# A change to a kernel

A Trainium2 kernel in raw Bass. Each change is traced through the code before it is run; then its result is given, and at the end why.

## The inputs

From the reference program:

~~~python
kernel_name = 'mk_early_fusion_embed_d1_tok_img768_r4_630dcc'
~~~

The reference program's inputs, by name, type and shape:

~~~text
x: float32 [16, 3, 128, 128]
x_txt: int32 [16, 128]
L0_tok_ln_weight: float32 [3840]
L0_tok_ln_bias: float32 [3840]
L0_tok_proj_weight: float32 [192, 3840]
L0_tok_proj_bias: float32 [192]
L0_txt_wte: float32 [50257, 192]
L0_txt_W_proj: float32 [512, 192]
L0_txt_ln_w: float32 [192]
L0_txt_ln_b: float32 [192]
L0_txt_W_val: float32 [512, 192]
L0_txt_W_out: float32 [192, 512]
L0_txt_trace0: float32 [8, 64, 64]
L0_attn_qkv_w: float32 [576, 192]
L0_attn_proj_w: float32 [192, 192]
L0_attn_proj_b: float32 [192]
L0_attn_rand_matrix: float32 [12, 16, 32]
L0_ffn_weight_t: int8 [192, 192]
L0_ffn_bias: float32 [192]
~~~

## The kernel

This version passes the check below. Parts that the changes do not touch are left out, as marked.

~~~python
from contextlib import ExitStack
import concourse.bass as bass
from concourse import mybir
ALU = mybir.AluOpType
ACT = mybir.ActivationFunctionType
AX = mybir.AxisListType
F32 = mybir.dt.float32
BF16 = mybir.dt.bfloat16
I32 = mybir.dt.int32
I8 = mybir.dt.int8
B, CH, IMG = 16, 3, 128
PATCH = 16
NW = IMG // PATCH
WIN = PATCH + 2
ROWS = CH * WIN
PIX = ROWS * WIN
PCH = -(-PIX // 128)
PK = PATCH * PATCH * 5 * CH
SEQ = 128
SPB = 8
TT = SEQ // SPB
D = 192
DA, DB = 128, D - 128
NHT, DT = 8, 64
HT = NHT * DT
NH, DH, M = 12, 16, 32
G = 3
HG = NH // G
GD, GM = HG * DH, HG * M
GO = GD + HG
NP = NW * NW
KB = PK // 8
ZB = PATCH // 2 * CH * WIN
TOK = NP + SEQ
PAIRS = B // 2
PT = 2 * TOK
EPS = 1e-5
ATT_EPS = 1e-12
ACT_SCALE = 0.02
EFF_SCALE = 0.02 * 0.01
LR, DECAY = 0.1, 0.99
MAGIC = 1.5 * 2.0 ** 23
def early_fusion_embed(nc, x, x_txt, ln_weight, ln_bias, proj_weight, proj_bias, wte, W_proj, ln_w, ln_b,
                       W_val, W_out, trace0, qkv_w, att_proj_w, att_proj_b, rand_matrix, ffn_w, ffn_b, out):
    with ExitStack() as ctx:
        def sb(name, shape, dt=F32):
            return ctx.enter_context(nc.sbuf_tensor(name, shape, dt))
        def sem(name):
            return ctx.enter_context(nc.semaphore(name))
        bank = [ctx.enter_context(nc.psum_tensor(f"bank{i}", [128, 512], F32)) for i in range(8)]
        ident = sb("ident", [128, 128])
        identb = sb("identb", [128, 128], BF16)
        ones = sb("ones", [128, 128])
        half = sb("half", [128, 16])
        kdiag = sb("kdiag", [GD, HG, M])
        edge = sb("edge", [128, B])
        inner = sb("inner", [128, 1])
        wqk = sb("wqk", [128, G, D])
        wv_a, wv_b = sb("wv_a", [DA, D]), sb("wv_b", [DB, D])
        wo_a, wo_b = sb("wo_a", [DA, D]), sb("wo_b", [DB, D])
        wqkT_a, wqkT_b = sb("wqkT_a", [DA, G * 128]), sb("wqkT_b", [DB, G * 128])
        wvoT_a, wvoT_b = sb("wvoT_a", [DA, 2 * D]), sb("wvoT_b", [DB + 1, 2 * D])
        headmask = sb("headmask", [128, GD])
        bdq, bdk = sb("bdq", [128, G, GM]), sb("bdk", [128, G, GM])
        ffn8_a, ffn8_b = sb("ffn8_a", [DA, D // 4], I32), sb("ffn8_b", [DB, D // 4], I32)
        ffnw_a, ffnw_b = sb("ffnw_a", [DA, D], BF16), sb("ffnw_b", [DB, D], BF16)
        fbias = sb("fbias", [128, D])
        norm = sb("norm", [128, 2, PK // 128])
        norm3 = sb("norm3", [128, 3, 2, PK // 128], BF16)
        sel = sb("sel", [6, 3, 128], BF16)
        junk = sb("junk", [128, PIX])
# ... lines 72 to 75 left out
        H = rows[:, 0:PAIRS * 3 * D].rearrange("p (t d) -> p t d", d=D)
# ... lines 77 to 93 left out
        mult = sb("mult", [128, PIX])
# ... lines 95 to 104 left out
        at = [0]
        def cut(parts, cols):
            lo = at[0]
            at[0] += cols
            return arena[0:parts, lo:at[0]]
        pw_a, pw_b = cut(DA, PK), cut(128, PK // 2)
        xc = cut(128, 2 * PCH * 128).rearrange("p (w n) -> p w n", w=2)
        xsq = cut(128, PIX)
        nrow = arena[0:6, at[0]:at[0] + PK // 2].bitcast(BF16)
# ... lines 114 to 116 left out
        U = cut(128, 4 * D).rearrange("p (j d) -> p j d", j=4)
        assert 2 * PCH * 128 >= PK // 2
        HP = arena[:, 14400 - NW * D:14400].rearrange("p (w d) -> p w d", w=NW)
        assert at[0] <= 14400 - NW * D
        at[0] = 0
# ... lines 122 to 142 left out
        ld = {n: sem(f"ld_{n}") for n in loads}
        ldpwa = [sem(f"ld_pwa{k}") for k in range(4)]
        ldx = [sem(f"ld_x{h}") for h in range(NW)]
        ldtok = [sem(f"ld_tok{t}") for t in range(TT + 2)]
        idx_zeroed, xp_zeroed, tr0_zeroed, bd_zeroed = sem("idx_zeroed"), sem("xp_zeroed"), sem("tr0_zeroed"), sem("bd_zeroed")
        dve_done, pool_done = sem("dve_done"), sem("pool_done")
        ident_ready, kdiag_ready, half_ready = sem("ident_ready"), sem("kdiag_ready"), sem("half_ready")
        ones_ready, edge_ready = sem("ones_ready"), sem("edge_ready")
        bd_ready, ffnw_ready, wp_ready, wf_ready, dg_ready = (
            sem("bd_ready"), sem("ffnw_ready"), sem("wp_ready"), sem("wf_ready"), sem("dg_ready"))
        norm3_ready = sem("norm3_ready")
        sel_ready, bc_mm, bc_read = sem("sel_ready"), sem("bc_mm"), sem("bc_read")
# ... lines 155 to 160 left out
        xc_ready, xsq_ready, pv_ready, pr_ready = sem("xc_ready"), sem("xsq_ready"), sem("pv_ready"), sem("pr_ready")
# ... lines 162 to 184 left out
        SHIFT = [(0, 0), (0, -1), (0, 1), (-1, 0), (1, 0)]
        def window(t4, dy, dx, rows=PATCH):
            return t4[:, :, 1 + dy:1 + dy + rows, 1 + dx:1 + dx + PATCH]
        def rows_of(col, t):
            lo = (SEQ, 0, 2 * SEQ)[t]
            return col[:, lo:lo + 128]
# ... lines 191 to 205 left out
        EARLY = list(batches())
        NE = len(EARLY)
        LATE = [([(wf_a[:, (4 * k + j) * 128:(4 * k + j + 1) * 128], j * DA) for j in range(4)],
# ... lines 209 to 211 left out
        TEXT_AT = {3: (0, 1), 5: (2, 3), 7: (4, 5, 6, 7)}
        def steps(eng, step):
            step(0, (True, False, False))
            step(1, (True, True, False))
            with eng.Fori(2, PAIRS, 1) as s:
                step(s, (True, True, True))
            step(PAIRS, (False, True, True))
            step(PAIRS + 1, (False, False, True))
        def wait_apart(eng, semaphore, count):
            eng.wait_ge(semaphore, count)
            eng.sem_inc(passed, 1)
        def freed(s, on, what):
            if not on[2]:
                return s + 1
            before = 3 * s - 4 if on[1] else 3 * s - 5
            order = ["proj", "v", "ffn"] if on[0] else ["proj", "ffn"]
            return before + order.index(what) + 1
        def freed6(s, on, what):
            if not on[2]:
                return s + 1
            return (2 * s - 2 if on[1] else 2 * s - 3) + ("proj", "v").index(what) + 1
        block = ctx.enter_context(nc.Block())
        @block.sync
        def _(sp):
            sp.dma_start(idx[:, 0:TT], x_txt.rearrange("b (s t) -> (b s) t", t=TT)).then_inc(ld["idx"], 16)
            sp.wait_ge(idx_zeroed, 1)
            sp.dma_start(idx[0:127, TT:TT + 2],
                         x_txt.rearrange("b (s t) -> (b s) t", t=TT)[1:128, 0:2]).then_inc(ld["idx2"], 16)
            for k in range(4):
                sl = slice(k * PK // 4, (k + 1) * PK // 4)
                sp.dma_start(pw_a[:, sl], proj_weight[0:DA, sl]).then_inc(ldpwa[k], 16)
            for k in range(2):
                sp.dma_start(pw_b[64 * k:64 * k + 64, :],
                             proj_weight[DA:D, k * PK // 2:(k + 1) * PK // 2]).then_inc(ld["pwb"], 16)
            sp.wait_ge(xp_zeroed, 4)
            for h in range(NW):
                y0, y1 = max(PATCH * h - 1, 0), min(PATCH * (h + 1) + 1, IMG)
                r0 = y0 - (PATCH * h - 1)
                for c in range(CH):
                    sp.dma_start(xp4[h * B:(h + 1) * B, c, r0:r0 + y1 - y0, 1:1 + IMG],
                                 x[:, c, y0:y1, :]).then_inc(ldx[h], 16)
            for b in range(B):
                if b == 0:
                    sp.wait_ge(hp_ready, NW)
                lo = (b % 2) * NP
                sp.dma_start(H[lo:lo + NP, 3 * (b // 2), :],
                             HP[b::B, :, :]).then_inc(regrouped[b // 2], 16)
            def step(s, on):
                if on[2]:
                    p = s - 2
                    sp.wait_ge(rows_freed, freed(s, on, "ffn"))
                    sp.dma_start(out[bass.ds(2 * p, 2), 0:NP, :],
                                 H[:, bass.ds(3 * p, 1), :].rearrange("p t d -> p (t d)")).then_inc(stored, 16)
                    sp.dma_start(out[bass.ds(2 * p, 2), NP:TOK, :].rearrange("b n d -> n b d"),
                                 H[:, bass.ds(3 * p + 1, 2), :]).then_inc(stored, 16)
            steps(sp, step)
            sp.wait_ge(stored, 32 * PAIRS)
        @block.scalar
        def _(act):
            act.dma_start(norm[:, 0, :], ln_weight.rearrange("(p k) -> p k", p=128)).then_inc(ld["norm"], 16)
            act.dma_start(norm[:, 1, :], ln_bias.rearrange("(p k) -> p k", p=128)).then_inc(ld["norm"], 16)
            act.dma_start(lnwt[:, :], ln_w.rearrange("(a k) -> a k", a=1).broadcast_to([128, D])).then_inc(ld["lnt"], 16)
            act.dma_start(lnbt[:, :], ln_b.rearrange("(a k) -> a k", a=1).broadcast_to([128, D])).then_inc(ld["lnt"], 16)
            act.dma_start(wp[:, :, 0:D], W_proj.rearrange("(j p) d -> p j d", p=128)).then_inc(ld["wp"], 16)
            act.wait_ge(norm3_ready, 3)
            for a in range(2):
                for q in range(3):
                    act.dma_start(nrow[3 * a + q:3 * a + q + 1, :],
                                  norm3[64 * a:64 * a + 64, q, :, :].rearrange("p v k -> p (v k)")).then_inc(ld["nrow"], 16)
            act.dma_start(wval[:, :, :], W_val.rearrange("(j p) d -> p j d", p=128)).then_inc(ld["wval"], 16)
            act.dma_start(wout_a[:, :], W_out[0:DA, :]).then_inc(ld["wout"], 16)
            act.dma_start(wout_b[:, :], W_out[DA:D, :]).then_inc(ld["wout"], 16)
            act.wait_ge(tr0_zeroed, 1)
            for e in range(2):
                act.dma_start(tr0[e * DT:(e + 1) * DT, :, e * DT:(e + 1) * DT],
                              trace0.rearrange("(j e) p q -> e p j q", e=2)[e]).then_inc(ld["tr0"], 16)
            for k in range(2):
                act.dma_start(wqk[k * GD:(k + 1) * GD, :, :],
                              qkv_w[k * D:(k + 1) * D, :].rearrange("(g p) d -> p g d", p=GD)).then_inc(ld["wqk"], 16)
            act.dma_start(wv_a[:, :], qkv_w[2 * D:2 * D + DA, :]).then_inc(ld["wv"], 16)
            act.dma_start(wv_b[:, :], qkv_w[2 * D + DA:3 * D, :]).then_inc(ld["wv"], 16)
            act.dma_start(wo_a[:, :], att_proj_w[0:DA, :]).then_inc(ld["wo"], 16)
            act.dma_start(wo_b[:, :], att_proj_w[DA:D, :]).then_inc(ld["wo"], 16)
            act.dma_start(pb_a[:, :], proj_bias[0:DA].rearrange("(k a) -> k a", a=1)).then_inc(ld["pb"], 16)
            act.dma_start(pb_b[:, :], proj_bias[DA:D].rearrange("(k a) -> k a", a=1)).then_inc(ld["pb"], 16)
            act.wait_ge(bd_zeroed, 2)
            for t, lo in ((bdq, 0), (bdk, GD)):
                for h in range(HG):
                    act.dma_start(t[lo + h * DH:lo + (h + 1) * DH, :, h * M:(h + 1) * M],
                                  rand_matrix.rearrange("(g h) d m -> h d g m", h=HG)[h]).then_inc(ld["rand"], 16)
            act.dma_start(ffn8_a[:, :], ffn_w[0:DA, :]).then_inc(ld["ffnw"], 16)
            act.dma_start(ffn8_b[:, :], ffn_w[DA:D, :]).then_inc(ld["ffnw"], 16)
            act.dma_start(fbias[:, :], ffn_b.rearrange("(a k) -> a k", a=1).broadcast_to([128, D])).then_inc(ld["fbias"], 16)
            act.dma_start(wvoT_b[DB:DB + 1, D:2 * D], att_proj_b.rearrange("(a k) -> a k", a=1)).then_inc(ld["aob"], 16)
            for n, (what, src, dst) in enumerate(EARLY):
# ... lines 307 to 321 left out
            def chain_copy(n, pairs):
                act.wait_ge(chain_mm, n)
                for dst, src in pairs:
                    ins = nc.scalar.copy(dst, src)
                ins.then_inc(chain_ready, 1)
# ... lines 327 to 330 left out
            for n, (src, dst) in enumerate(LATE[0:3]):
                act.wait_ge(wt_mm, NE + n + 1)
                nc.scalar.copy(dst, bank[(0, 1, 4, 6)[n]][:, :].rearrange("p (j d) -> p j d", d=dst.shape[2])).then_inc(wt_evac, 1)
            def patch_squares(w):
                act.wait_ge(xc_ready, w + 1)
                if w >= 1:
                    act.wait_ge(pv_ready, w)
                nc.scalar.activation(xsq, xc[:, w % 2, 0:PIX], ACT.Square).then_inc(xsq_ready, 1)
            def patch_evac(w):
                for k in range(2):
                    act.wait_ge(px_mm, 2 * w + k + 1)
                    if w >= 2 and k == 0:
                        act.wait_ge(pm_mm, w - 1)
                    nc.scalar.copy(xcT[:, w % 2, 4 * k:4 * k + 4, :].rearrange("p c n -> p (c n)"),
                                   bank[6 + k][:, :]).then_inc(px_evac, 1)
# ... lines 346 to 357 left out
            def step(s, on):
# ... lines 359 to 377 left out
                if on[0]:
                    for g in range(G):
                        act.wait_ge(qk_mm, 3 * s + g + 1)
                        z = bank[4 + g % 2]
                        nc.scalar.activation(Sq[GD:128, g, :], z[0:GD, 0:PT], ACT.Square)
                        nc.scalar.copy(Sq[0:GD, g, :], z[0:GD, 0:PT]).then_inc(q_split, 1)
                    for g in range(G):
                        act.wait_ge(k_copied, 3 * s + g + 1)
                        nc.scalar.activation(Sk[0:GD, g, :], Sk[GD:128, g, :], ACT.Square).then_inc(k_squared, 1)
                    act.wait_ge(v_mm, s + 1)
                    nc.scalar.copy(va[:, 0:2, :, 0:GD],
# ... lines 389 to 398 left out
        def _(pool):
            chain = [0]
            def link(ins):
                chain[0] += 1
                ins.then_inc(pool_done, 1)
                pool.wait_ge(pool_done, chain[0])
            nc.gpsimd.memset(idx[:, TT:TT + 2], 0).then_inc(idx_zeroed, 1)
            link(nc.gpsimd.memset(ident[:, :], 0.0))
            nc.gpsimd.affine_select(out=ident[:, :], in_=ident[:, :], compare_op=ALU.not_equal, fill=1.0, base=0,
                                    pattern=[[-1, 128]], channel_multiplier=1).then_inc(ident_ready, 1)
            link(nc.gpsimd.memset(sel[:, :, :], 1.0))
            flat = sel[:, :, :].rearrange("p a n -> p (a n)")
            nc.gpsimd.affine_select(out=flat[:, 0:192], in_=flat[:, 0:192], compare_op=ALU.is_ge, fill=0.0, base=2,
                                    pattern=[[0, 192]], channel_multiplier=-1).then_inc(sel_ready, 1)
            nc.gpsimd.affine_select(out=flat[:, 192:384], in_=flat[:, 192:384], compare_op=ALU.is_ge, fill=0.0, base=-3,
                                    pattern=[[0, 192]], channel_multiplier=1).then_inc(sel_ready, 1)
            for t in range(TT + 2):
                if t == 0:
                    pool.wait_ge(ld["idx"], 16)
                if t == TT:
                    pool.wait_ge(ld["idx2"], 16)
                pool.indirect_dma_start(tok[:, t, :], None, wte,
                                        bass.IndirectOffsetOnAxis(idx[:, t:t + 1], 0)).then_inc(ldtok[t], 16)
            nc.gpsimd.memset(half[:, :], -0.5).then_inc(half_ready, 1)
            link(nc.gpsimd.memset(kdiag[:, :, :], -0.125))
            link(nc.gpsimd.affine_select(out=kdiag[:, :, :], in_=kdiag[:, :, :], compare_op=ALU.is_ge, fill=0.0,
                                         base=0, pattern=[[-DH, HG], [0, M]], channel_multiplier=1))
            nc.gpsimd.affine_select(out=kdiag[:, :, :], in_=kdiag[:, :, :], compare_op=ALU.is_ge, fill=0.0,
                                    base=DH - 1, pattern=[[DH, HG], [0, M]],
                                    channel_multiplier=-1).then_inc(kdiag_ready, 1)
            link(nc.gpsimd.memset(edge[:, :], 1.0))
            nc.gpsimd.affine_select(out=edge[:, :], in_=edge[:, :], compare_op=ALU.not_equal, fill=0.0,
                                    base=-(SPB - 1), pattern=[[-SPB, B]], channel_multiplier=1).then_inc(edge_ready, 1)
            nc.gpsimd.memset(xc[:, :, PIX:PCH * 128], 0.0).then_inc(xc_padded, 1)
            pool.wait_ge(half_ready, 1)
            for g in range(TT // 4):
                pool.wait_ge(ts_ready, 4 * g + 4)
                sl = slice(4 * g, 4 * g + 4)
                link(nc.gpsimd.tensor_scalar(tve[:, sl], tmv[:, sl, 1], EPS, None, ALU.add))
                nc.gpsimd.tensor_tensor(trs[:, sl], tve[:, sl], half[:, 0:4], ALU.pow).then_inc(tr_ready, 1)
            link(nc.gpsimd.memset(mult[:, :], 0.0))
            for n, (dy, dx) in enumerate(SHIFT):
                v = window(mult4, dy, dx)
                ins = nc.gpsimd.tensor_scalar(v, v, 1.0, None, ALU.add)
                if n < 4:
                    link(ins)
            ins.then_inc(mult_ready, 1)
            for w in range(NW):
                pool.wait_ge(pv_ready, w + 1)
                link(nc.gpsimd.tensor_scalar(pve[:, w:w + 1], pvar[:, w:w + 1], EPS, None, ALU.add))
                nc.gpsimd.tensor_tensor(prs[:, w:w + 1], pve[:, w:w + 1], half[:, 0:1], ALU.pow).then_inc(pr_ready, 1)
            pool.wait_ge(ld["fbias"], 16)
            fb3 = fbias[:, :].rearrange("p (a d) -> p a d", a=1).broadcast_to([128, 3, D])
            def step(s, on):
                if on[0]:
                    wait_apart(pool, ln1_mv, s + 1)
                    nc.gpsimd.tensor_scalar(ve1, mv1[:, :, 1], EPS, None, ALU.add).then_inc(ln1_ve, 1)
                    pool.wait_ge(ln1_ve, s + 1)
                    nc.gpsimd.tensor_tensor(rs1, ve1, half[:, 0:3], ALU.pow).then_inc(ln1_rstd, 1)
                if on[2]:
                    wait_apart(pool, ln2_mv, s - 1)
                    nc.gpsimd.tensor_scalar(ve2, mv2[:, :, 1], EPS, None, ALU.add).then_inc(ln2_ve, 1)
                    pool.wait_ge(ln2_ve, s - 1)
                    nc.gpsimd.tensor_tensor(rs2, ve2, half[:, 0:3], ALU.pow).then_inc(ln2_rstd, 1)
                    nc.gpsimd.tensor_tensor(hb, H[:, bass.ds(3 * (s - 2), 3), :], fb3, ALU.add).then_inc(hb_ready, 1)
            steps(pool, step)
        @block.vector
        def _(dve):
            chain = [0]
            def link(ins):
                chain[0] += 1
                ins.then_inc(dve_done, 1)
                dve.wait_ge(dve_done, chain[0])
            nc.vector.memset(xp[:, :, 0:1], 0.0).then_inc(xp_zeroed, 1)
            nc.vector.memset(xp[:, :, IMG + 1:IMG + 2], 0.0).then_inc(xp_zeroed, 1)
            nc.vector.memset(xp4[0:B, :, 0, 1:1 + IMG], 0.0).then_inc(xp_zeroed, 1)
            nc.vector.memset(xp4[96:128, :, WIN - 1, 1:1 + IMG], 0.0).then_inc(xp_zeroed, 1)
            dve.wait_ge(ld["norm"], 32)
            for q in range(3):
                nc.vector.tensor_copy(norm3[:, q], norm[:, :, :]).then_inc(norm3_ready, 1)
                dve.wait_ge(norm3_ready, q + 1)
                if q < 2:
                    link(nc.vector.tensor_tensor(norm[:, :, :], norm[:, :, :], norm3[:, q], ALU.subtract))
            nc.vector.memset(tr0[:, :, :], 0.0).then_inc(tr0_zeroed, 1)
            nc.vector.memset(bdq[:, :, :], 0.0).then_inc(bd_zeroed, 1)
            nc.vector.memset(bdk[:, :, :], 0.0).then_inc(bd_zeroed, 1)
            nc.vector.memset(xh[:, :, D:D + 1], 1.0).then_inc(xh_set, 1)
            nc.vector.memset(xhT_a[:, :, 0:1], 0.0).then_inc(xhT_zeroed, 1)
            nc.vector.memset(xhT_b[:, :, 0:1], 0.0).then_inc(xhT_zeroed, 1)
            nc.vector.memset(wf_a[:, :], 0.0).then_inc(wf_zeroed, 1)
            nc.vector.memset(wf_b[:, :], 0.0).then_inc(wf_zeroed, 1)
            def weigh(n):
                pw, c, cst = (pw_a, n, cst_a) if n < 8 else (pw_b, n - 8, cst_b)
                if n >= 8:
                    dve.wait_ge(ld["pwb"], 32)
                elif n % 2 == 0:
                    dve.wait_ge(ldpwa[n // 2], 16)
                p = pw[:, c * KB:(c + 1) * KB]
                dve.wait_ge(bc_mm, n + 1)
                link(nc.vector.tensor_tensor_reduce(junk[:, 0:KB], p, bank[3 + 2 * (n % 3)][:, 0:KB], 1.0, 0.0,
                                                    ALU.mult, ALU.add, cst[:, 2 + c:3 + c]))
                nc.vector.tensor_tensor(p, p, bank[2 + 2 * (n % 3)][:, 0:KB], ALU.mult).then_inc(bc_read, 1)
            for n in range(8):
                weigh(n)
            dve.wait_ge(ld["wp"], 16)
# ... lines 504 to 506 left out
                                               ALU.mult, ALU.add, wp[:, j, D:D + 1])
                ins = nc.vector.tensor_tensor(wp[:, j, 0:D], wp[:, j, 0:D], lnwt[:, :], ALU.mult)
            ins.then_inc(wp_ready, 1)
            for n in range(8, 12):
                weigh(n)
            dve.wait_ge(edge_ready, 1)
            link(nc.vector.tensor_reduce(inner[:, :], edge[:, :], AX.X, ALU.min))
            dve.wait_ge(xh_set, 1)
            def text_stats(g):
                for t in range(4 * g, 4 * g + 4):
                    dve.wait_ge(ldtok[t], 16)
                    ins = nc.vector.bn_stats(tst[:, t, :], tok[:, t, :])
                link(ins)
                for t in range(4 * g, 4 * g + 4):
                    nc.vector.bn_aggr(tmv[:, t, :], tst[:, t, :]).then_inc(ts_ready, 1)
            def text_norm(g):
                dve.wait_ge(tr_ready, g + 1)
                dve.wait_ge(ts_ready, 4 * g + 4)
                for t in range(4 * g, 4 * g + 4):
                    ins = nc.vector.tensor_scalar(xh[:, t, 0:D], tok[:, t, :], tmv[:, t, 0:1], trs[:, t:t + 1],
                                                  ALU.subtract, ALU.mult)
                if g == TT // 4 - 1:
                    link(ins)
                    ins = nc.vector.tensor_scalar(xhm[:, :, :], xh[:, TT - 2:TT, :], inner[:, 0:1], None, ALU.mult)
                ins.then_inc(xh_ready, 1)
            def fold(pw, wf4, rows, copies):
                src = pw.rearrange("p (i j s c) -> p s c i j", i=rows, j=PATCH, s=5)
                for n in copies:
                    v = window(wf4, *SHIFT[n], rows)
                    ins = nc.vector.tensor_tensor(v, v, src[:, n], ALU.add)
                    if n < 4:
                        link(ins)
                return ins
            wfa4 = wf_a[:, 0:PIX].rearrange("p (r c s) -> p c r s", c=CH, s=WIN)
            wfb4 = wf_b[:, ZB:ZB + PIX].rearrange("p (r c s) -> p c r s", c=CH, s=WIN)
            text_stats(0)
            dve.wait_ge(wf_zeroed, 2)
            dve.wait_ge(bc_read, 12)
            fold(pw_a, wfa4, PATCH, (0, 1))
            text_stats(1)
            text_norm(0)
            text_stats(2)
            text_norm(1)
            text_stats(3)
            text_norm(2)
            fold(pw_a, wfa4, PATCH, (2,))
            text_norm(3)
            fold(pw_a, wfa4, PATCH, (3, 4)).then_inc(wf_ready, 1)
            fold(pw_b, wfb4, PATCH // 2, range(5)).then_inc(wf_ready, 1)
            nc.vector.tensor_reduce(cst_a[:, 0:1], cst_a[:, 2:10], AX.X, ALU.add)
            link(nc.vector.tensor_reduce(cst_b[:, 0:1], cst_b[:, 2:6], AX.X, ALU.add))
            dve.wait_ge(ld["pb"], 32)
            nc.vector.tensor_tensor(cst_a[:, 1:2], cst_a[:, 0:1], pb_a[:, :], ALU.add)
            link(nc.vector.tensor_tensor(cst_b[0:DB, 0:1], cst_b[0:DB, 0:1], pb_b[:, :], ALU.add))
            dve.wait_ge(ident_ready, 1)
            nc.vector.tensor_scalar(dg_a[:, :], ident[:, :], cst_a[:, 1:2], None, ALU.mult)
            nc.vector.tensor_scalar(dg_b[0:DB, :], ident[0:DB, 0:DB], cst_b[0:DB, 0:1], None, ALU.mult)
            nc.vector.tensor_scalar(dg_b[DB:128, :], ident[DB:128, DB:128], cst_b[DB:128, 0:1], None,
                                    ALU.mult).then_inc(dg_ready, 1)
            nc.vector.memset(ones[:, :], 1.0).then_inc(ones_ready, 1)
            link(nc.vector.memset(trT[:, :, :], 0.0))
            def attention_constants():
                dve.wait_ge(ld["rand"], 16 * 2 * HG)
                dve.wait_ge(kdiag_ready, 1)
                kd = kdiag[:, :, :].rearrange("p h m -> p (h m)")
                nc.vector.tensor_scalar(bdq[0:GD, :, :], bdq[0:GD, :, :], 0.5, None, ALU.mult)
                nc.vector.tensor_scalar(bdk[GD:128, :, :], bdk[GD:128, :, :], 0.5, None, ALU.mult)
                for g in range(G):
                    nc.vector.tensor_copy(bdq[GD:128, g, :], kd)
                    ins = nc.vector.tensor_copy(bdk[0:GD, g, :], kd)
                ins.then_inc(bd_ready, 1)
                dve.wait_ge(ld["ffnw"], 32)
                nc.vector.tensor_copy(ffnw_a[:, :], ffn8_a[:, :].bitcast(I8))
                nc.vector.tensor_copy(ffnw_b[:, :], ffn8_b[:, :].bitcast(I8)).then_inc(ffnw_ready, 1)
                nc.vector.tensor_copy(identb[:, :], ident[:, :]).then_inc(ident_ready, 1)
                link(nc.vector.memset(headmask[:, :], 0.0))
                for h in range(HG):
                    ins = nc.vector.memset(headmask[h * M:(h + 1) * M, h * DH:(h + 1) * DH], 1.0)
                link(ins)
            def patch_centre(w):
# ... lines 587 to 597 left out
                nc.vector.tensor_scalar(xc[:, w % 2, 0:PIX].rearrange("p (r s) -> p r s", s=WIN), win,
                                        nmu[:, w:w + 1], None, ALU.add).then_inc(xc_ready, 1)
            def patch_var(w):
                dve.wait_ge(xsq_ready, w + 1)
                nc.vector.tensor_tensor_reduce(junk[:, :], xsq, mult[:, :], 1.0 / PK, 0.0, ALU.mult, ALU.add,
                                               pvar[:, w:w + 1]).then_inc(pv_ready, 1)
            def patch_out(w):
                dve.wait_ge(pr_ready, w + 1)
                dve.wait_ge(pm_mm, w + 1)
                nc.vector.scalar_tensor_tensor(out=HP[:, w, :], in0=bank[4 + w % 2][:, 0:D], scalar=prs[:, w:w + 1],
                                               in1=cbc[:, :], op0=ALU.mult, op1=ALU.add).then_inc(hp_ready, 1)
            def trace_step():
                dve.wait_ge(chain_mm, 2)
                dve.wait_ge(wt_evac, NE)
                for e in range(2):
                    lo, hi = e * DT, (e + 1) * DT
                    ins = nc.vector.scalar_tensor_tensor(
                        out=trT[lo:hi, :, lo:hi],
                        in0=bank[0][lo:hi, :].rearrange("p (j q) -> p j q", j=4)[:, :, lo:hi],
                        scalar=LR / (B * (SEQ - 2)), in1=tr0T[lo:hi, :, lo:hi], op0=ALU.mult, op1=ALU.add)
                ins.then_inc(chain_ready, 1)
            patch_centre(0)
            dve.wait_ge(wt_mm, NE + 4)
            dve.wait_ge(wt_evac, NE + 3)
            nc.vector.tensor_tensor(wfT[:, :, DA:D], wfT[:, :, DA:D],
                                    bank[6][:, :].rearrange("p (j d) -> p j d", d=DB), ALU.add).then_inc(wfT_ready, 1)
# ... lines 624 to 639 left out
            def step(s, on):
# ... lines 641 to 671 left out
                if on[0]:
                    for g in range(G):
                        dve.wait_ge(qk_mm, 3 * s + g + 1)
                        z = bank[4 + g % 2]
                        nc.vector.tensor_copy(Sk[GD:128, g, :], z[GD:128, 0:PT]).then_inc(k_copied, 1)
                if on[2]:
                    dve.wait_ge(ln2_rstd, s - 1)
# ... lines 679 to 682 left out
                    dve.wait_ge(xn2_ready, s - 1)
                    nc.vector.tensor_scalar(xn2, xn2, 1.0 / ACT_SCALE, MAGIC, ALU.mult, ALU.add).then_inc(xr_ready, 1)
                    dve.wait_ge(xr_ready, 2 * s - 3)
                    nc.vector.tensor_scalar(xn2, xn2, MAGIC + 127.0, MAGIC - 128.0, ALU.min, ALU.max).then_inc(xr_ready, 1)
                    dve.wait_ge(xr_ready, 2 * s - 2)
                    nc.vector.tensor_scalar(q8[:, :], xn2, MAGIC, None, ALU.subtract).then_inc(q8_ready, 1)
                if on[1]:
                    dve.wait_ge(kv_mm, s)
# ... lines 691 to 699 left out
                    nc.vector.reciprocal(rden[:, 1:3], bank[5][:, 0:2 * G * GO].rearrange(
                        "p (t g n) -> p t g n", t=2, g=G)[:, :, :, GD:GO]).then_inc(rden_ready, 1)
                    dve.wait_ge(out_mm, 2 * s)
                    nc.vector.reciprocal(rden[:, 0], tiles[0].rearrange("p (g n) -> p g n", g=G)[:, :, GD:GO]).then_inc(
                        rden_ready, 1)
                    for t in (1, 2, 0):
                        dve.wait_ge(rden_ready, 2 * s - 1 if t else 2 * s)
                        ins = nc.vector.scalar_tensor_tensor(
                            out=orow[:, t, :].rearrange("p (g h d) -> p g h d", g=G, h=HG),
# ... lines 709 to 712 left out
                if on[2]:
# ... lines 714 to 717 left out
                    nc.vector.scalar_tensor_tensor(out=Hp[:, 2, :], in0=bank[1][:, 0:D], scalar=EFF_SCALE,
                                                   in1=hb[:, 2, :], op0=ALU.mult, op1=ALU.add).then_inc(rows_freed, 1)
                if on == (True, True, False):
                    for p in range(2, PAIRS):
# ... lines 722 to 724 left out
        def _(pe):
            def turn(dst, src, lo=0, idt=ident):
                n = src.shape[0]
                return nc.tensor.transpose(dst, src, idt[lo:lo + n, lo:lo + n])
            def spread(n):
                if n >= 3:
                    pe.wait_ge(bc_read, n - 2)
                c, which = n % 4, (0, 2, 1)[n // 4]
                for k in range(2):
                    ins = nc.tensor.matmul(bank[2 + 2 * (n % 3) + k][:, 0:KB], sel[:, which, :],
                                           nrow4[:, k, 16 * c:16 * c + 16, :], start=True, stop=True)
                ins.then_inc(bc_mm, 1)
            need = {"wqk": [("wqk", 32)], "wvo": [("wv", 32), ("wo", 32)], "wval": [("wval", 16)],
                    "wout": [("wout", 32)], "tr0": [("tr0", 32)]}
            def early(n):
                what, src, dst = EARLY[n]
                for name, count in need.get(what, []):
                    pe.wait_ge(ld[name], count)
                if what == "wp":
                    pe.wait_ge(wp_ready, 1)
                if n >= 2:
                    pe.wait_ge(wt_evac, n - 1)
                for a, c in src:
                    ins = turn(bank[n % 2][0:a.shape[1], c:c + a.shape[0]], a)
                ins.then_inc(wt_mm, 1)
            pe.wait_ge(sel_ready, 2)
            pe.wait_ge(ld["nrow"], 96)
            for n in range(12):
                spread(n)
                if n == 0:
                    pe.wait_ge(ident_ready, 1)
                if n >= 4:
                    early(n - 4)
            for n in range(8, NE):
                early(n)
            pe.wait_ge(bc_read, 12)
            for g in range(TT // 4):
                pe.wait_ge(xh_ready, g + 1)
                for k, (lo, hi) in enumerate(((0, DA), (DA, D + 1))):
                    if g >= 1:
                        pe.wait_ge(tt_evac, 2 * g + k - 1)
                    for t in range(4):
                        ins = turn(bank[4 + k][0:hi - lo, t * 128:(t + 1) * 128], xh[:, 4 * g + t, lo:hi])
                    ins.then_inc(tt_mm, 1)
                for t in range(4 * g, 4 * g + 4):
                    if t == TT - 2:
                        pe.wait_ge(ldtok[TT], 16)
                    if t == TT - 1:
                        pe.wait_ge(ldtok[TT + 1], 16)
                    elif t + 2 < TT:
                        pe.wait_ge(ldtok[t + 2], 16)
                    q = xh[:, t, :] if t < TT - 2 else xhm[:, t - (TT - 2), :]
                    nc.tensor.matmul(bank[2][:, 0:D], q[:, 0:DA], tok[:, t + 2, :], start=(t == 0), stop=(t == TT - 1))
                    ins = nc.tensor.matmul(bank[3][0:DB + 1, 0:D], q[:, DA:D + 1], tok[:, t + 2, :],
                                           start=(t == 0), stop=(t == TT - 1))
            ins.then_inc(c_mm, 1)
            def text_rows(p):
                if p == 0:
                    pe.wait_ge(chain_ready, 4)
                if p >= 2:
                    pe.wait_ge(tx_evac, p - 1)
                for b in (2 * p, 2 * p + 1):
                    ins = accumulate(bank[p % 2][:, (b % 2) * D:(b % 2 + 1) * D],
                                     [(xhT_a[:, b, 0:SEQ], gs_a[:, :]), (xhT_b[:, b, 0:SEQ], gs_b[:, :])])
                ins.then_inc(tx_mm, 1)
            def patch_turn(w):
                pe.wait_ge(xc_ready, w + 1)
                for k in range(2):
                    if w >= 1:
                        pe.wait_ge(px_evac, 2 * w + k - 1)
                    for c in range(4):
                        j = 4 * k + c
                        ins = turn(bank[6 + k][:, c * 128:(c + 1) * 128], xc[:, w % 2, j * 128:(j + 1) * 128])
                    ins.then_inc(px_mm, 1)
            def patch_mul(w):
                pe.wait_ge(px_evac, 2 * w + 2)
                if w == 0:
                    pe.wait_ge(wfT_ready, 1)
                if w == 1:
                    pe.wait_ge(cbc_ready, 1)
                if w >= 2:
                    pe.wait_ge(hp_ready, w - 1)
                for j in range(PCH):
                    ins = nc.tensor.matmul(bank[4 + w % 2][:, 0:D], xcT[:, w % 2, j, :], wfT[:, j, :],
                                           start=(j == 0), stop=(j == PCH - 1))
                ins.then_inc(pm_mm, 1)
            def accumulate(dst, pairs):
                for n, (a, b) in enumerate(pairs):
                    ins = nc.tensor.matmul(dst, a, b, start=(n == 0), stop=(n == len(pairs) - 1))
                return ins
            def chain_a():
                pe.wait_ge(cs_ready, 1)
                accumulate(bank[2][:, :], [(cs_a[:, 0:DA], wpT_a[:, :]), (cs_b[:, 0:DA], wpT_b[:, :])])
                accumulate(bank[3][0:DB, :], [(cs_a[:, DA:D], wpT_a[:, :]),
                                              (cs_b[:, DA:D], wpT_b[:, :])]).then_inc(chain_mm, 1)
            def chain_b():
                pe.wait_ge(chain_ready, 1)
                pe.wait_ge(wt_evac, NE + 1)
                for j in range(4):
                    sl = slice(j * 128, (j + 1) * 128)
                    ins = accumulate(bank[0][:, sl], [(wvalT_a[:, sl], m1_a[:, sl]), (wvalT_b[:, sl], m1_b[:, sl])])
                ins.then_inc(chain_mm, 1)
            def chain_c():
                pe.wait_ge(chain_ready, 2)
                for j in range(4):
                    ins = accumulate(bank[2 + j // 2][:, (j % 2) * D:(j % 2 + 1) * D], [(trT[:, j, :], woutT[:, j, :])])
                ins.then_inc(chain_mm, 1)
            def chain_d():
                pe.wait_ge(chain_ready, 3)
                pe.wait_ge(wt_evac, NE + 2)
                accumulate(bank[0][:, 0:D], [(wp[:, j, 0:DA], U[:, j, :]) for j in range(4)])
                accumulate(bank[1][0:DB + 1, 0:D],
                           [(wp[:, j, DA:D + 1], U[:, j, :]) for j in range(4)]).then_inc(chain_mm, 1)
            chain_a()
            for n, (src, dst) in enumerate(LATE):
                if n < 2:
                    pe.wait_ge(wf_ready, 1)
                    pe.wait_ge(wt_evac, NE)
                else:
                    pe.wait_ge(wf_ready, 2)
                    pe.wait_ge(tt_evac, TT // 2)
                for a, c in src:
                    lo = 64 * (n == 3)
# ... lines 848 to 851 left out
            nc.tensor.matmul(bank[5][:, 0:DA], ones[:, :], dg_a[:, :], start=True, stop=True)
            nc.tensor.matmul(bank[5][:, DA:D], ones[:, :], dg_b[:, :], start=True, stop=True).then_inc(cbc_mm, 1)
            pe.wait_ge(xc_padded, 1)
            pe.wait_ge(wfT_ready, 1)
# ... lines 856 to 875 left out
            def turn_rows(what, dst_sem):
                for k, (lo, hi) in enumerate(((0, DA), (DA, D))):
                    for t in range(3):
                        ins = turn(rows_of(bank[6 + k][0:hi - lo, :], t), what[:, t, lo:hi])
                    ins.then_inc(dst_sem, 1)
# ... lines 881 to 984 left out
_INS = ["x", "x_txt", "L0_tok_ln_weight", "L0_tok_ln_bias", "L0_tok_proj_weight", "L0_tok_proj_bias", "L0_txt_wte",
        "L0_txt_W_proj", "L0_txt_ln_w", "L0_txt_ln_b", "L0_txt_W_val", "L0_txt_W_out", "L0_txt_trace0",
        "L0_attn_qkv_w", "L0_attn_proj_w", "L0_attn_proj_b", "L0_attn_rand_matrix", "L0_ffn_weight_t", "L0_ffn_bias"]
_OUT = ((B, TOK, D), "float32")
def kernel(**inputs):
# ... lines 990 to 995 left out
    for name in _INS:
# ... lines 997 to 1000 left out
        args.append(nc.dram_tensor(f"in_{name}_dram", a.shape, _mybir.dt.from_np(a.dtype), kind="ExternalInput").ap())
    dt = _mybir.dt.from_np(_np.dtype(_OUT[1]))
    args.append(nc.dram_tensor("out_dram", _OUT[0], dt, kind="ExternalOutput").ap())
# ... lines 1004 to 1007 left out
~~~

## The check

Each version is built for the chip and then run in the instruction-level simulator with its race detector on. The run must end, and the outputs must be finite and agree with the reference within bounds. A version can fail by a data race, a semaphore race, a deadlock, NaN or inf, wrong values, a read of memory that it has not written, or a refusal by the build. The simulator fills memory that was never written with NaN and refuses most reads of bytes that still belong to an earlier tile.

## Change 1, to the kernel above

~~~diff
--- before.py
+++ after.py
@@ -52,7 +52,7 @@
         identb = sb("identb", [128, 128], BF16)
         ones = sb("ones", [128, 128])
         half = sb("half", [128, 16])
-        kdiag = sb("kdiag", [GD, HG, M])
+        kdiag = sb("kdiag", [128, HG, M])
         edge = sb("edge", [128, B])
         inner = sb("inner", [128, 1])
         wqk = sb("wqk", [128, G, D])
@@ -61,6 +61,7 @@
         wqkT_a, wqkT_b = sb("wqkT_a", [DA, G * 128]), sb("wqkT_b", [DB, G * 128])
         wvoT_a, wvoT_b = sb("wvoT_a", [DA, 2 * D]), sb("wvoT_b", [DB + 1, 2 * D])
         headmask = sb("headmask", [128, GD])
+        rnd = sb("rnd", [128, G, M])
         bdq, bdk = sb("bdq", [128, G, GM]), sb("bdk", [128, G, GM])
         ffn8_a, ffn8_b = sb("ffn8_a", [DA, D // 4], I32), sb("ffn8_b", [DB, D // 4], I32)
         ffnw_a, ffnw_b = sb("ffnw_a", [DA, D], BF16), sb("ffnw_b", [DB, D], BF16)
@@ -144,7 +145,7 @@
         ldpwa = [sem(f"ld_pwa{k}") for k in range(4)]
         ldx = [sem(f"ld_x{h}") for h in range(NW)]
         ldtok = [sem(f"ld_tok{t}") for t in range(TT + 2)]
-        idx_zeroed, xp_zeroed, tr0_zeroed, bd_zeroed = sem("idx_zeroed"), sem("xp_zeroed"), sem("tr0_zeroed"), sem("bd_zeroed")
+        idx_zeroed, xp_zeroed, tr0_zeroed = sem("idx_zeroed"), sem("xp_zeroed"), sem("tr0_zeroed")
         dve_done, pool_done = sem("dve_done"), sem("pool_done")
         ident_ready, kdiag_ready, half_ready = sem("ident_ready"), sem("kdiag_ready"), sem("half_ready")
         ones_ready, edge_ready = sem("ones_ready"), sem("edge_ready")
@@ -230,19 +231,33 @@
             if not on[2]:
                 return s + 1
             return (2 * s - 2 if on[1] else 2 * s - 3) + ("proj", "v").index(what) + 1
+        def rows_bank(n):
+            return 2 + 2 * (n % 3) if n < 8 else 6
+        def norm_rows(eng, a):
+            for q in range(3):
+                eng.wait_ge(norm3_ready, q + 1)
+                eng.dma_start(nrow[3 * a + q:3 * a + q + 1, :],
+                              norm3[64 * a:64 * a + 64, q, :, :].rearrange("p v k -> p (v k)")).then_inc(ld["nrow"], 16)
         block = ctx.enter_context(nc.Block())
         @block.sync
         def _(sp):
             sp.dma_start(idx[:, 0:TT], x_txt.rearrange("b (s t) -> (b s) t", t=TT)).then_inc(ld["idx"], 16)
+            sp.dma_start(norm[:, 0, :], ln_weight.rearrange("(p k) -> p k", p=128)).then_inc(ld["norm"], 16)
             sp.wait_ge(idx_zeroed, 1)
             sp.dma_start(idx[0:127, TT:TT + 2],
                          x_txt.rearrange("b (s t) -> (b s) t", t=TT)[1:128, 0:2]).then_inc(ld["idx2"], 16)
-            for k in range(4):
+            def load_pw(k):
                 sl = slice(k * PK // 4, (k + 1) * PK // 4)
                 sp.dma_start(pw_a[:, sl], proj_weight[0:DA, sl]).then_inc(ldpwa[k], 16)
+            load_pw(0)
+            load_pw(1)
+            norm_rows(sp, 0)
+            load_pw(2)
+            load_pw(3)
             for k in range(2):
                 sp.dma_start(pw_b[64 * k:64 * k + 64, :],
                              proj_weight[DA:D, k * PK // 2:(k + 1) * PK // 2]).then_inc(ld["pwb"], 16)
+            sp.wait_ge(ld["wo"], 32)
             sp.wait_ge(xp_zeroed, 4)
             for h in range(NW):
                 y0, y1 = max(PATCH * h - 1, 0), min(PATCH * (h + 1) + 1, IMG)
@@ -268,16 +283,18 @@
             sp.wait_ge(stored, 32 * PAIRS)
         @block.scalar
         def _(act):
-            act.dma_start(norm[:, 0, :], ln_weight.rearrange("(p k) -> p k", p=128)).then_inc(ld["norm"], 16)
             act.dma_start(norm[:, 1, :], ln_bias.rearrange("(p k) -> p k", p=128)).then_inc(ld["norm"], 16)
             act.dma_start(lnwt[:, :], ln_w.rearrange("(a k) -> a k", a=1).broadcast_to([128, D])).then_inc(ld["lnt"], 16)
             act.dma_start(lnbt[:, :], ln_b.rearrange("(a k) -> a k", a=1).broadcast_to([128, D])).then_inc(ld["lnt"], 16)
             act.dma_start(wp[:, :, 0:D], W_proj.rearrange("(j p) d -> p j d", p=128)).then_inc(ld["wp"], 16)
-            act.wait_ge(norm3_ready, 3)
-            for a in range(2):
-                for q in range(3):
-                    act.dma_start(nrow[3 * a + q:3 * a + q + 1, :],
-                                  norm3[64 * a:64 * a + 64, q, :, :].rearrange("p v k -> p (v k)")).then_inc(ld["nrow"], 16)
+            norm_rows(act, 1)
+            for k in range(2):
+                act.dma_start(wqk[k * GD:(k + 1) * GD, :, :],
+                              qkv_w[k * D:(k + 1) * D, :].rearrange("(g p) d -> p g d", p=GD)).then_inc(ld["wqk"], 16)
+            act.dma_start(wv_a[:, :], qkv_w[2 * D:2 * D + DA, :]).then_inc(ld["wv"], 16)
+            act.dma_start(wv_b[:, :], qkv_w[2 * D + DA:3 * D, :]).then_inc(ld["wv"], 16)
+            act.dma_start(wo_a[:, :], att_proj_w[0:DA, :]).then_inc(ld["wo"], 16)
+            act.dma_start(wo_b[:, :], att_proj_w[DA:D, :]).then_inc(ld["wo"], 16)
             act.dma_start(wval[:, :, :], W_val.rearrange("(j p) d -> p j d", p=128)).then_inc(ld["wval"], 16)
             act.dma_start(wout_a[:, :], W_out[0:DA, :]).then_inc(ld["wout"], 16)
             act.dma_start(wout_b[:, :], W_out[DA:D, :]).then_inc(ld["wout"], 16)
@@ -285,20 +302,11 @@
             for e in range(2):
                 act.dma_start(tr0[e * DT:(e + 1) * DT, :, e * DT:(e + 1) * DT],
                               trace0.rearrange("(j e) p q -> e p j q", e=2)[e]).then_inc(ld["tr0"], 16)
-            for k in range(2):
-                act.dma_start(wqk[k * GD:(k + 1) * GD, :, :],
-                              qkv_w[k * D:(k + 1) * D, :].rearrange("(g p) d -> p g d", p=GD)).then_inc(ld["wqk"], 16)
-            act.dma_start(wv_a[:, :], qkv_w[2 * D:2 * D + DA, :]).then_inc(ld["wv"], 16)
-            act.dma_start(wv_b[:, :], qkv_w[2 * D + DA:3 * D, :]).then_inc(ld["wv"], 16)
-            act.dma_start(wo_a[:, :], att_proj_w[0:DA, :]).then_inc(ld["wo"], 16)
-            act.dma_start(wo_b[:, :], att_proj_w[DA:D, :]).then_inc(ld["wo"], 16)
             act.dma_start(pb_a[:, :], proj_bias[0:DA].rearrange("(k a) -> k a", a=1)).then_inc(ld["pb"], 16)
             act.dma_start(pb_b[:, :], proj_bias[DA:D].rearrange("(k a) -> k a", a=1)).then_inc(ld["pb"], 16)
-            act.wait_ge(bd_zeroed, 2)
-            for t, lo in ((bdq, 0), (bdk, GD)):
-                for h in range(HG):
-                    act.dma_start(t[lo + h * DH:lo + (h + 1) * DH, :, h * M:(h + 1) * M],
-                                  rand_matrix.rearrange("(g h) d m -> h d g m", h=HG)[h]).then_inc(ld["rand"], 16)
+            for k in range(2):
+                act.dma_start(rnd[k * GD:(k + 1) * GD, :, :],
+                              rand_matrix.rearrange("(g h) d m -> (h d) g m", h=HG)).then_inc(ld["rand"], 16)
             act.dma_start(ffn8_a[:, :], ffn_w[0:DA, :]).then_inc(ld["ffnw"], 16)
             act.dma_start(ffn8_b[:, :], ffn_w[DA:D, :]).then_inc(ld["ffnw"], 16)
             act.dma_start(fbias[:, :], ffn_b.rearrange("(a k) -> a k", a=1).broadcast_to([128, D])).then_inc(ld["fbias"], 16)
@@ -420,12 +428,6 @@
                 pool.indirect_dma_start(tok[:, t, :], None, wte,
                                         bass.IndirectOffsetOnAxis(idx[:, t:t + 1], 0)).then_inc(ldtok[t], 16)
             nc.gpsimd.memset(half[:, :], -0.5).then_inc(half_ready, 1)
-            link(nc.gpsimd.memset(kdiag[:, :, :], -0.125))
-            link(nc.gpsimd.affine_select(out=kdiag[:, :, :], in_=kdiag[:, :, :], compare_op=ALU.is_ge, fill=0.0,
-                                         base=0, pattern=[[-DH, HG], [0, M]], channel_multiplier=1))
-            nc.gpsimd.affine_select(out=kdiag[:, :, :], in_=kdiag[:, :, :], compare_op=ALU.is_ge, fill=0.0,
-                                    base=DH - 1, pattern=[[DH, HG], [0, M]],
-                                    channel_multiplier=-1).then_inc(kdiag_ready, 1)
             link(nc.gpsimd.memset(edge[:, :], 1.0))
             nc.gpsimd.affine_select(out=edge[:, :], in_=edge[:, :], compare_op=ALU.not_equal, fill=0.0,
                                     base=-(SPB - 1), pattern=[[-SPB, B]], channel_multiplier=1).then_inc(edge_ready, 1)
@@ -443,6 +445,17 @@
                 if n < 4:
                     link(ins)
             ins.then_inc(mult_ready, 1)
+            for t in range(TT + 2):
+                pool.wait_ge(ldtok[t], 16)
+            link(nc.gpsimd.memset(kdiag[:, :, :], -0.125))
+            for k in range(2):
+                half_k = kdiag[k * GD:(k + 1) * GD, :, :]
+                link(nc.gpsimd.affine_select(out=half_k, in_=half_k, compare_op=ALU.is_ge, fill=0.0,
+                                             base=0, pattern=[[-DH, HG], [0, M]], channel_multiplier=1))
+                nc.gpsimd.affine_select(out=half_k, in_=half_k, compare_op=ALU.is_ge, fill=0.0,
+                                        base=DH - 1, pattern=[[DH, HG], [0, M]],
+                                        channel_multiplier=-1).then_inc(kdiag_ready, 1)
+            pool.wait_ge(kdiag_ready, 2)
             for w in range(NW):
                 pool.wait_ge(pv_ready, w + 1)
                 link(nc.gpsimd.tensor_scalar(pve[:, w:w + 1], pvar[:, w:w + 1], EPS, None, ALU.add))
@@ -480,8 +493,6 @@
                 if q < 2:
                     link(nc.vector.tensor_tensor(norm[:, :, :], norm[:, :, :], norm3[:, q], ALU.subtract))
             nc.vector.memset(tr0[:, :, :], 0.0).then_inc(tr0_zeroed, 1)
-            nc.vector.memset(bdq[:, :, :], 0.0).then_inc(bd_zeroed, 1)
-            nc.vector.memset(bdk[:, :, :], 0.0).then_inc(bd_zeroed, 1)
             nc.vector.memset(xh[:, :, D:D + 1], 1.0).then_inc(xh_set, 1)
             nc.vector.memset(xhT_a[:, :, 0:1], 0.0).then_inc(xhT_zeroed, 1)
             nc.vector.memset(xhT_b[:, :, 0:1], 0.0).then_inc(xhT_zeroed, 1)
@@ -493,11 +504,12 @@
                     dve.wait_ge(ld["pwb"], 32)
                 elif n % 2 == 0:
                     dve.wait_ge(ldpwa[n // 2], 16)
+                lo = rows_bank(n)
                 p = pw[:, c * KB:(c + 1) * KB]
                 dve.wait_ge(bc_mm, n + 1)
-                link(nc.vector.tensor_tensor_reduce(junk[:, 0:KB], p, bank[3 + 2 * (n % 3)][:, 0:KB], 1.0, 0.0,
+                link(nc.vector.tensor_tensor_reduce(junk[:, 0:KB], p, bank[lo + 1][:, 0:KB], 1.0, 0.0,
                                                     ALU.mult, ALU.add, cst[:, 2 + c:3 + c]))
-                nc.vector.tensor_tensor(p, p, bank[2 + 2 * (n % 3)][:, 0:KB], ALU.mult).then_inc(bc_read, 1)
+                nc.vector.tensor_tensor(p, p, bank[lo][:, 0:KB], ALU.mult).then_inc(bc_read, 1)
             for n in range(8):
                 weigh(n)
             dve.wait_ge(ld["wp"], 16)
@@ -507,8 +519,6 @@
                                                ALU.mult, ALU.add, wp[:, j, D:D + 1])
                 ins = nc.vector.tensor_tensor(wp[:, j, 0:D], wp[:, j, 0:D], lnwt[:, :], ALU.mult)
             ins.then_inc(wp_ready, 1)
-            for n in range(8, 12):
-                weigh(n)
             dve.wait_ge(edge_ready, 1)
             link(nc.vector.tensor_reduce(inner[:, :], edge[:, :], AX.X, ALU.min))
             dve.wait_ge(xh_set, 1)
@@ -540,18 +550,20 @@
             wfa4 = wf_a[:, 0:PIX].rearrange("p (r c s) -> p c r s", c=CH, s=WIN)
             wfb4 = wf_b[:, ZB:ZB + PIX].rearrange("p (r c s) -> p c r s", c=CH, s=WIN)
             text_stats(0)
+            text_stats(1)
+            text_norm(0)
+            weigh(8)
+            text_stats(2)
+            text_norm(1)
+            weigh(9)
+            text_stats(3)
+            text_norm(2)
+            weigh(10)
+            text_norm(3)
+            weigh(11)
             dve.wait_ge(wf_zeroed, 2)
             dve.wait_ge(bc_read, 12)
-            fold(pw_a, wfa4, PATCH, (0, 1))
-            text_stats(1)
-            text_norm(0)
-            text_stats(2)
-            text_norm(1)
-            text_stats(3)
-            text_norm(2)
-            fold(pw_a, wfa4, PATCH, (2,))
-            text_norm(3)
-            fold(pw_a, wfa4, PATCH, (3, 4)).then_inc(wf_ready, 1)
+            fold(pw_a, wfa4, PATCH, range(5)).then_inc(wf_ready, 1)
             fold(pw_b, wfb4, PATCH // 2, range(5)).then_inc(wf_ready, 1)
             nc.vector.tensor_reduce(cst_a[:, 0:1], cst_a[:, 2:10], AX.X, ALU.add)
             link(nc.vector.tensor_reduce(cst_b[:, 0:1], cst_b[:, 2:6], AX.X, ALU.add))
@@ -566,14 +578,16 @@
             nc.vector.memset(ones[:, :], 1.0).then_inc(ones_ready, 1)
             link(nc.vector.memset(trT[:, :, :], 0.0))
             def attention_constants():
-                dve.wait_ge(ld["rand"], 16 * 2 * HG)
-                dve.wait_ge(kdiag_ready, 1)
-                kd = kdiag[:, :, :].rearrange("p h m -> p (h m)")
-                nc.vector.tensor_scalar(bdq[0:GD, :, :], bdq[0:GD, :, :], 0.5, None, ALU.mult)
-                nc.vector.tensor_scalar(bdk[GD:128, :, :], bdk[GD:128, :, :], 0.5, None, ALU.mult)
-                for g in range(G):
-                    nc.vector.tensor_copy(bdq[GD:128, g, :], kd)
-                    ins = nc.vector.tensor_copy(bdk[0:GD, g, :], kd)
+                dve.wait_ge(ld["rand"], 32)
+                dve.wait_ge(kdiag_ready, 2)
+                for t, lo in ((bdq, 0), (bdk, GD)):
+                    for g in range(G):
+                        nc.vector.scalar_tensor_tensor(
+                            out=t[lo:lo + GD, g, :].rearrange("p (h m) -> p h m", h=HG),
+                            in0=rnd[lo:lo + GD, g, :].unsqueeze(1).broadcast_to([GD, HG, M]), scalar=-4.0,
+                            in1=kdiag[lo:lo + GD, :, :], op0=ALU.mult, op1=ALU.mult)
+                        ins = nc.vector.tensor_copy(t[GD - lo:128 - lo, g, :].rearrange("p (h m) -> p h m", h=HG),
+                                                    kdiag[GD - lo:128 - lo, :, :])
                 ins.then_inc(bd_ready, 1)
                 dve.wait_ge(ld["ffnw"], 32)
                 nc.vector.tensor_copy(ffnw_a[:, :], ffn8_a[:, :].bitcast(I8))
@@ -728,10 +742,10 @@
                 return nc.tensor.transpose(dst, src, idt[lo:lo + n, lo:lo + n])
             def spread(n):
                 if n >= 3:
-                    pe.wait_ge(bc_read, n - 2)
+                    pe.wait_ge(bc_read, n - 2 if n <= 8 else n)
                 c, which = n % 4, (0, 2, 1)[n // 4]
                 for k in range(2):
-                    ins = nc.tensor.matmul(bank[2 + 2 * (n % 3) + k][:, 0:KB], sel[:, which, :],
+                    ins = nc.tensor.matmul(bank[rows_bank(n) + k][:, 0:KB], sel[:, which, :],
                                            nrow4[:, k, 16 * c:16 * c + 16, :], start=True, stop=True)
                 ins.then_inc(bc_mm, 1)
             need = {"wqk": [("wqk", 32)], "wvo": [("wv", 32), ("wo", 32)], "wval": [("wval", 16)],
@@ -749,15 +763,12 @@
                 ins.then_inc(wt_mm, 1)
             pe.wait_ge(sel_ready, 2)
             pe.wait_ge(ld["nrow"], 96)
-            for n in range(12):
+            pe.wait_ge(ident_ready, 1)
+            for n in range(9):
                 spread(n)
-                if n == 0:
-                    pe.wait_ge(ident_ready, 1)
-                if n >= 4:
-                    early(n - 4)
-            for n in range(8, NE):
+            for n in range(NE):
                 early(n)
-            pe.wait_ge(bc_read, 12)
+            pe.wait_ge(bc_read, 8)
             for g in range(TT // 4):
                 pe.wait_ge(xh_ready, g + 1)
                 for k, (lo, hi) in enumerate(((0, DA), (DA, D + 1))):
@@ -766,6 +777,8 @@
                     for t in range(4):
                         ins = turn(bank[4 + k][0:hi - lo, t * 128:(t + 1) * 128], xh[:, 4 * g + t, lo:hi])
                     ins.then_inc(tt_mm, 1)
+                if g < 3:
+                    spread(9 + g)
                 for t in range(4 * g, 4 * g + 4):
                     if t == TT - 2:
                         pe.wait_ge(ldtok[TT], 16)
~~~

### Trace

1. The hunks, in order.
   - `kdiag` goes from 64 to 128 partitions. `rnd` [128, 3, 32] is new. `bd_zeroed` goes.
   - `rows_bank` and `norm_rows` are new.
   - SP gains one `norm` load, three `nrow` DMAs and a wait on `ld["wo"]`.
   - ACT loses those loads. Its `wqk`, `wv` and `wo` loads move up, and eight `rand` loads become two into `rnd`.
   - Pool builds `kdiag` later, in two halves, after waiting on all `ldtok`.
   - DVE drops the `bdq`/`bdk` memsets, moves `weigh(8..11)` between the text steps, folds `pw_a` in one run and builds `bdq`/`bdk` from `rnd`.
   - PE does spreads 0..8, then all `early`, then spreads 9..11 inside the text loop, on banks 6 and 7.

2. Shared load counts. `ld["norm"]` gets 16 from SP and 16 from ACT, and DVE waits for 32. `ld["nrow"]` gets 3 × 16 from each queue, and PE waits for 96. The Trainium skill's DMA page warns that a partial count on a shared semaphore says nothing about one DMA. Both waits here ask for the whole total, so every load must have landed.

3. Source of the `nrow` DMAs. `eng.wait_ge(norm3_ready, q + 1)` precedes the read of `norm3[:, q]`. DVE's copy of slice q carries increment q+1, and later DVE work writes only `norm` and the other slices of `norm3`. Destination rows 3a+q are six separate rows.

4. Could SP, ACT and DVE block each other at the start? SP issues its `norm` load before any wait. ACT issues its own first. DVE does four memsets and then waits for 32, so `norm3_ready` reaches 3. SP's `idx_zeroed` comes from Pool's first instruction. ACT then issues through `wo_b` without a further wait, so SP's `wait_ge(ld["wo"], 32)` is met. `tr0_zeroed` follows the `norm3` loop on DVE, and nothing before it needs `tr0`. No cycle.

5. Banks of `spread`. For n = 0..7 the pairs are (2,3), (4,5), (6,7) in rotation, and n = 8..11 all use (6,7).
   - n=3 reuses n=0's banks and waits for `bc_read` 1.
   - n=7 reuses n=4's and waits for 5.
   - n=8 reuses n=5's and waits for 6.
   - n=9 reuses n=8's and waits for 9; n=10 waits for 10 and n=11 for 11.

   Is `bc_read` enough to free both banks? The reduce on bank lo+1 is closed by `link` before the multiply that reads bank lo and increments `bc_read`. Each reuse therefore follows both reads.

6. Text banks against the late weights. `pe.wait_ge(bc_read, 8)` replaces 12. The text loop writes banks 4, 5, 2 and 3, whose last spreads are n=7 (4,5) and n=6 (2,3); count 8 covers both. Weighs 8..11 read only banks 6 and 7. The bank 2 and 3 accumulations run from t=0 to 15, and no spread in the loop has `start=True` there, so their bits survive. Separate banks also leave no collision between PE and DVE.

7. Deadlock between PE and DVE.
   - Before the text loop, PE needs weighs 0..5 for spread 8. An `early` of `wp` needs `wp_ready`, which follows weigh 7, and that needs `bc_mm` 8 from spread 7, already issued.
   - DVE does text_stats(0), text_stats(1), text_norm(0) → `xh_ready` 1, then weigh(8), which needs `bc_mm` 9 from spread 8.
   - PE at g=0 transposes, then spread(9) waits for `bc_read` 9, given by weigh(8). DVE's stats(2), norm(1) → `xh_ready` 2; weigh(9) needs `bc_mm` 10, issued at g=0.
   - PE at g=1: spread(10) waits for 10, from weigh(9).
   - PE at g=2: `xh_ready` 3 from norm(2); spread(11) waits for 11, from weigh(10).
   - At g=3 PE needs `xh_ready` 4; norm(3) comes before weigh(11), whose `bc_mm` 12 was issued at g=2.

   Each wait points to something earlier. ACT's evacuation lines for `tt_evac` are left out, as are the `batches` lines.

8. Pool in that loop. `tr_ready` needs only `ts_ready` 4g+4, and the kdiag block now lies behind this loop and `mult`, so it cannot delay it. Its waits on `ldtok[0..17]` are for gathers Pool itself issued earlier. kdiag also lies before the `pv_ready` loop, so a DVE wait on `kdiag_ready` 2 inside `attention_constants` needs no patch work. Its call site is left out.

9. kdiag values. The memset is linked over 128 partitions. For each half the first select is linked; the second increments `kdiag_ready`, and the other half's select touches other partitions. Half 0 keeps -0.125 where 0 ≤ p-16h ≤ 15. Does half 1 count p from 64 or from 0? Counted from 64, `DH - 1 + DH*h - p` is at most 63-64 = -1, the whole half becomes 0, and values would be wrong. The earlier selects all start at partition 0, and the Trainium skill does not say. A channel index counted within the operand, as its iteration dimensions are, gives the same mask in both halves. This is unknown behaviour, and weighs on confidence only.

10. `rnd` and `bdq`/`bdk`. `"(g h) d m -> (h d) g m"` merges h (stride 512) and d (stride 32), 16 × 32 = 512, so the merge is one step. Both halves are loaded, count 32. For lo=0, `bdq[0:64, g]` gets rnd·(-4)·kdiag: on the diagonal block -4·-0.125 = 0.5, the old factor, and 0 elsewhere. `bdq[64:128]` gets kdiag. For lo=64 the halves of `bdk` swap: `t[GD - lo:128 - lo]` is 0:64. All 128 × 128 columns of each g are written, which replaces the memsets. Product by powers of two is exact, and `rnd` is finite, so the off-diagonal zeros hold no NaN.

11. Operand rules there. Both SBUF inputs start at the same partition lo, so the two-quadrant hazard of VectorE does not arise. The step of 0 in `in0` is in a free dimension of a read and is only a broadcast. `bd_ready` sits on the last copy; the preceding writes are earlier on VectorE, whose queue is FIFO. No printed line still waits on `bd_zeroed`.

12. Folds. `dve.wait_ge(bc_read, 12)` still precedes them, and weigh(11) precedes it in DVE order. `range(5)` links n=0..3, so each add into `wf_a` follows the last. `wf_ready` is given twice as before, and LATE on bank 6 waits for count 2, after the last read of banks 6 and 7.

13. `nrow` is now read until spread(11). It shares arena columns with a buffer whose line is left out. The assert on `2 * PCH * 128` suggests `xcT`, filled only after `patch_turn`, which PE issues after the text loop. Nothing printed overwrites it early.

14. Space: `rnd` adds 384 bytes per partition and `kdiag` none; the total cannot be formed.

15. Weighing: no printed fault was found. The riskiest new accesses are spreads 9..11 on banks 6 and 7, closed by `pe.wait_ge(bc_read, n - 2 if n <= 8 else n)`, together with the select on partitions 64:128, which rests on an index counted from the operand's start. The version is expected to pass; wrong values would be the next candidate.

Verdict before the run: it passes the check (chance of passing: 82 in 100).

### Result

The version passed the check.

## Why change 1 passed

A near version failed with a data race:

~~~text
RaceCondition: Serialization hazard (Pool instruction with Q7 core 0 reading SBUF partitions 64-79 then Pool instruction with Q7 core 4 reading SBUF partitions 64-79): the earlier instruction is Pool instruction #52 and engine Pool is only synchronized with Pool instructions through #51 when the current instruction issues; two Q7 cores both reading, or both writing, the same 16 SBUF partitions at the same time can corrupt data and hang the Pool engine (seen on trn2 hardware). Make the Pool engine wait for the earlier instruction's completion before it issues the current one.
Earlier instruction:
[cut]
~~~

From that version to this one:

~~~diff
--- before.py
+++ after.py
@@ -258,4 +258,5 @@
                 sp.dma_start(pw_b[64 * k:64 * k + 64, :],
                              proj_weight[DA:D, k * PK // 2:(k + 1) * PK // 2]).then_inc(ld["pwb"], 16)
+            sp.wait_ge(ld["wo"], 32)
             sp.wait_ge(xp_zeroed, 4)
             for h in range(NW):
@@ -455,4 +456,5 @@
                                         base=DH - 1, pattern=[[DH, HG], [0, M]],
                                         channel_multiplier=-1).then_inc(kdiag_ready, 1)
+            pool.wait_ge(kdiag_ready, 2)
             for w in range(NW):
                 pool.wait_ge(pv_ready, w + 1)
@@ -765,7 +767,5 @@
             for n in range(9):
                 spread(n)
-                if n >= 3:
-                    early(n - 3)
-            for n in range(6, NE):
+            for n in range(NE):
                 early(n)
             pe.wait_ge(bc_read, 8)
@@ -778,4 +778,6 @@
                         ins = turn(bank[4 + k][0:hi - lo, t * 128:(t + 1) * 128], xh[:, 4 * g + t, lo:hi])
                     ins.then_inc(tt_mm, 1)
+                if g < 3:
+                    spread(9 + g)
                 for t in range(4 * g, 4 * g + 4):
                     if t == TT - 2:
@@ -789,6 +791,4 @@
                     ins = nc.tensor.matmul(bank[3][0:DB + 1, 0:D], q[:, DA:D + 1], tok[:, t + 2, :],
                                            start=(t == 0), stop=(t == TT - 1))
-                if g < 3:
-                    spread(9 + g)
             ins.then_inc(c_mm, 1)
             def text_rows(p):
~~~

The easiest place to break is the new half 1 of `kdiag`. `half_k = kdiag[k * GD:(k + 1) * GD, :, :]` with k = 1 starts at partition 64. The rule is that the Q7 cores are counted from the operand's start partition, so core 0 serves partitions 64-79 there. The next Pool computation, `tensor_scalar(pve[:, w:w + 1], pvar[:, w:w + 1], ...)`, starts at 0, so core 4 serves them.

The last `affine_select` is not linked; it only increments `kdiag_ready`. `pool.wait_ge(pv_ready, w + 1)` waits for DVE's work, not for that select. The added `pool.wait_ge(kdiag_ready, 2)` makes Pool wait for both closing selects.

The near version lacks that line. Its message names core 0, then core 4, both reading partitions 64-79, with Pool synchronized only through #51. Likely #51 is the linked first select of half 1, #52 the unlinked second, and the later instruction the first `pve` add; the message as shown does not name them. The message states the rule about two cores. The Trainium skill's GPSIMD page supports the need for a semaphore wait, but warns of a different case, a stale read after another core's write.

The old `kdiag` had 64 partitions and started at 0, so each partition kept its core.

The trace in hindsight. The pass was forecast without closing the decisive risk. Steps 8 and 9 reached the `kdiag` block and never asked which core serves partitions 64-79 in the next Pool instruction; `pool.wait_ge(kdiag_ready, 2)` went unmentioned. Step 15 called the spreads and the select on partitions 64:128 the riskiest accesses, the select only for its mask index; the spreads' counts in step 5 do recount.

Step 9's open question is settled for the simulator: the mask in half 1 gave right values, so the index counts from the operand's start; on a chip, not run. Step 13 guessed at a left-out arena line, and steps 7 and 8 left `tt_evac`, `batches` and the call site unseen; the pass showed no fault there.

To carry over. When a change adds a Pool compute operand that starts at a partition other than 0, work out which Q7 core serves each 16 partitions in it and in the Pool instructions before and after it on those partitions. Where the cores differ, look for a Pool wait on the earlier instruction's completion.
